# A change to a kernel

A Trainium2 kernel in raw Bass. Each change is traced through the code before it is run; then its result is given, and at the end why.

## The inputs

The reference program's inputs, by name, type and shape:

~~~text
x: float32 [8, 256, 128]
ctx_1024: float32 [8, 64, 128]
L0_attn_W_Q: float32 [16, 64, 128]
L0_attn_W_K: float32 [16, 64, 128]
L0_attn_W_V: float32 [16, 64, 128]
L0_attn_W_O: float32 [16, 128, 64]
L0_xattn_Wq: float32 [128, 128]
L0_xattn_bq: float32 [128]
L0_xattn_Wk: float32 [128, 128]
L0_xattn_bk: float32 [128]
L0_xattn_Wv: float32 [128, 128]
L0_xattn_bv: float32 [128]
L0_xattn_Wo: float32 [128, 128]
L0_xattn_bo: float32 [128]
L0_ffn_router_w: float32 [128, 14]
L0_ffn_rms_w: float32 [14, 128]
L0_ffn_w1: float32 [14, 128, 256]
L0_ffn_w2: float32 [14, 256, 128]
L0_ffn_rms_w_s: float32 [2, 128]
L0_ffn_w1_s: float32 [2, 128, 256]
L0_ffn_w2_s: float32 [2, 256, 128]
L1_attn_W_q: float32 [512, 128]
L1_attn_W_k: float32 [512, 128]
L1_attn_W_v: float32 [128, 128]
L1_attn_W_alpha_w: float32 [512, 128]
L1_attn_W_alpha_b: float32 [512]
L1_attn_W_o: float32 [128, 128]
L1_xattn_Wq: float32 [128, 128]
L1_ffn_router_w: float32 [64, 128]
L1_ffn_e_bias: float32 [64]
L1_ffn_Wg: float32 [64, 128, 64]
L1_ffn_Wu: float32 [64, 128, 64]
L1_ffn_Wd: float32 [64, 64, 128]
L1_ffn_SWg: float32 [128, 128]
L1_ffn_SWu: float32 [128, 128]
L1_ffn_SWd: float32 [128, 128]
~~~

## The kernel

This version passes the check below. Parts that the changes do not touch are left out, as marked.

~~~python
import math
from contextlib import ExitStack
import numpy as np
import concourse.bass as bass
from concourse import mybir
from concourse.alu_op_type import AluOpType as ALU
ACT = mybir.ActivationFunctionType
AX = mybir.AxisListType
F32 = mybir.dt.float32
F32R = mybir.dt.float32r
I32 = mybir.dt.int32
U32 = mybir.dt.uint32
ds = bass.ds
B, S, D = 8, 256, 128
N = B * S
T = N // 128
SC = 64
CH = 512
NC_ = N // CH
# ... lines 20 to 22 left out
E0, E0R, HID = 16, 14, 256
H1 = 8
E1, I1, K1 = 64, 64, 8
NT = (2 * N + E0R * 127) // 128
RING = 4
# ... lines 28 to 32 left out
def decoder_program(nc, a, out):
# ... lines 34 to 39 left out
    COUNTS_ON = {
# ... lines 41 to 48 left out
        "hs_ready": ("s_ready", B * PAIRS + 1),
# ... lines 50 to 53 left out
        "yt_done": ("xh_done", B + 1),
        "hot_done": ("xl_done", B + 1),
# ... lines 56 to 60 left out
        "we_in": ("raw_in1", B * SPLITS // 4 * 16),
        "decay_out": ("split_out0", B * SPLITS // 4 * 16),
        "coef_out": ("split_out1", B * SPLITS // 4 * 16),
        "te_done": ("acc_free", B + 2),
        "tok_done": ("halves", 1),
        "pidx_done": ("sel2_done", 1),
# ... lines 67 to 73 stand in the diff
        "ys_out2": ("w_qk_in", 32),
        "ys_out3": ("l1_in", 16 * 7),
    }
    def sem(name):
        name = COUNTS_ON[name][0] if name in COUNTS_ON else name
        if name not in sems:
            sems[name] = ctx.enter_context(nc.semaphore(name))
        return sems[name]
    def on(name, n):
        return COUNTS_ON[name][1] + n
    def sb(name, shape, dt=F32, scope=ctx):
        return scope.enter_context(nc.sbuf_tensor(name, shape, dt))
    with ctx:
        PS = ctx.enter_context(nc.psum_tensor("PS", [128, 8 * CH], F32))
        def bank(n, w=CH, k=1):
            return PS[:, n * CH:n * CH + (k - 1) * CH + w]
        Xp = sb("Xp", [128, (B + 1) * S])
        X = Xp[:, S:].rearrange("p (t d) -> p t d", d=D)
# ... lines 92 to 166 left out
        WR = [sb(f"WR{k}", [128, 2 * HID], F32, sa) for k in range(2)]
        WS = [sb(f"WS{k}", [128, 4 * HID], F32R, sa) for k in range(2)]
# ... lines 169 to 175 left out
        sc = ExitStack()
        XS = sb("XS", [128, T, 128], F32, sc)
# ... lines 178 to 187 stand in the diff
        lm = sb("lm", [128, T], F32, sx)
        lz = sb("lz", [128, T], F32, sx)
# ... lines 190 to 193 left out
        chosen = sb("chosen", [128, E0R, T], F32, sx)
        upto = sb("upto", [128, E0R, T], F32, sx)
        pos = sb("pos", [128, E0R, T], F32, sx)
        posA = sb("posA", [128, E0R, T], F32, sx)
        posB = sb("posB", [128, E0R, T], F32, sx)
        over = sb("over", [128, E0R, T], F32, sx)
        ntile = sb("ntile", [128, E0R], F32, sx)
        ctile = sb("ctile", [128, E0R], F32, sx)
        stile = sb("stile", [128, E0R], F32, sx)
        pext = sb("pext", [128, 2, T], F32, sx)
        pslot = sb("pslot", [128, 2, T], F32, sx)
        jslot = sb("jslot", [128, 2, T], F32, sx)
        rslot = sb("rslot", [128, 2, T], F32, sx)
        te = sb("te", [128, NT], F32, sx)
        tei = sb("tei", [128, NT], I32, sx)
        tok = sb("tok", [128, NT], U32, sx)
        iota128 = sb("iota128", [128, 128], F32, sx)
        iotaJ = sb("iotaJ", [128, NT], F32, sx)
        iotaK = sb("iotaK", [128, T], F32, sx)
        tokid = sb("tokid", [128, T], F32, sx)
        notfirst = sb("notfirst", [128, E0R, T], F32, sx)
        below = sb("below", [128, 128], F32, sx)
        XG = [sb(f"XG{r}", [128, 128], F32, sx) for r in range(RING)]
        xTs = [sb(f"xTs{r}", [128, 128], F32, sx) for r in range(2)]
# ... lines 218 to 224 stand in the diff
        sc.close()
        sd = ExitStack()
# ... lines 227 to 293 left out
        FHL = sb("FHL", [128, 4, CH], F32R, sf)
        OT1 = U4[:, :, :].rearrange("p a c -> p (a c)")
# ... lines 296 to 302 stand in the diff
        SP_GROUPS = ((0, 8), (8, 12), (12, 16))
        decay = nc.dram_tensor("decay", (H1 * B, S), F32, kind="Internal").ap()
        coef = nc.dram_tensor("coef", (E1, N), F32, kind="Internal").ap()
        w12f = nc.dram_tensor("w12f", (E0, 128, 2 * HID), F32, kind="Internal").ap()
        xrows = nc.dram_tensor("xrows", (N, 128), F32, kind="Internal").ap()
        yrows = nc.dram_tensor("yrows", (NT * 128, 128), F32, kind="Internal").ap()
# ... lines 309 to 322 left out
            return brow[:, n * 128:n * 128 + 128].rearrange("p (o d) -> p o d", o=1).to_broadcast([128, w, 128])
        def cols(start, n):
# ... lines 325 to 332 stand in the diff
        def ln_stats(dve, n, c, src=None):
            for t in tiles(c):
                dve.bn_stats(st[:, t, :], src(t) if src else X[:, t, :]).then_inc(sem("ln_st"), 1)
            for t in tiles(c):
# ... lines 337 to 339 left out
        def ln_factors(pool, n, c):
            cc, k = slice(4 * c, 4 * c + 4), NC_ * n + c
            pool.wait_ge(sem("ln_mv"), k + 1)
            pool.tensor_scalar(ms[:, cc], mv[:, cc, 1], LN_EPS, None, ALU.add).then_inc(sem("ln_factor"), 1)
            pool.tensor_scalar(nm[:, cc], mv[:, cc, 0], -1.0, None, ALU.mult).then_inc(sem("ln_factor"), 1)
            pool.wait_ge(sem("ln_factor"), 4 * k + 2)
            pool.tensor_tensor(rs[:, cc], ms[:, cc], neghalf[:, cc], ALU.pow).then_inc(sem("ln_factor"), 1)
            pool.wait_ge(sem("ln_factor"), 4 * k + 3)
            pool.tensor_tensor(nb[:, cc], nm[:, cc], rs[:, cc], ALU.mult).then_inc(sem("ln_factor"), 1)
        def ln_norm(act, n, c, src=None):
            act.wait_ge(sem("ln_factor"), 4 * (NC_ * n + c) + 4)
            for t in tiles(c):
                act.activation(X[:, t, :], src(t) if src else X[:, t, :], ACT.Identity, scale=rs[:, t:t + 1],
                               bias=nb[:, t:t + 1]).then_inc(sem("ln_x"), 1)
        def ln_transpose(pe, n, c, src=None, ready=None):
            for t in tiles(c):
                pe.wait_ge(sem(ready or "ln_x"), t + 1 if ready else T * n + t + 1)
                last = pe.transpose(ln_bank(n, c)[:, t % 4 * 128:t % 4 * 128 + 128], (src or X)[:, t, :], ident[:, :])
            last.then_inc(sem("ln_T"), 1)
        def ln_bank(n, c):
            return bank(c % 2 if n == 2 else c)
        def ln_hi(act, n, c):
            act.wait_ge(sem("ln_T"), NC_ * n + c + 1)
            act.activation(XTh[:, c * CH:c * CH + CH], ln_bank(n, c), ACT.Copy).then_inc(sem("ln_hi"), 1)
        def ln_lo(dve, n, c):
            dve.wait_ge(sem("ln_hi"), NC_ * n + c + 1)
            dve.tensor_tensor(XTl[:, c * CH:c * CH + CH], ln_bank(n, c), XTh[:, c * CH:c * CH + CH].bitcast(F32),
                              ALU.subtract).then_inc(sem("ln_lo"), 1)
# ... lines 368 to 377 left out
        slot_xT, slot_h, slot_hT, slot_y = bank(4, 128), bank(5, HID), bank(6, HID), bank(7, 128)
# ... lines 379 to 385 left out
        def _(sp):
# ... lines 387 to 393 left out
            sp.dma_start(X, a["x"]).then_inc(sem("x_in"), 16)
# ... lines 395 to 405 left out
            def split_out(i, m):
# ... lines 407 to 409 left out
                else:
                    sp.dma_start(flat(w12f, i * 4 + q), WS[m % 2][:, 0:2 * HID].bitcast(F32)).then_inc(sem(f"split_out{m % 2}"), 16)
# ... lines 412 to 420 left out
                sp.wait_ge(sem("split_done"), i * SPLITS + SPLITS + 2)
                split_out(i, SPLITS - 1)
# ... lines 423 to 429 stand in the diff
                             XS[:, 4 * c:4 * c + 4, :]).then_inc(sem("xs_out"), 16)
            for j in range(NT):
                sp.wait_ge(sem("yt_done"), on("yt_done", j + 1))
                sp.dma_start(yrows[j * 128:j * 128 + 128, :], Y[j % RING][:, :]).then_inc(sem(f"ys_out{j % RING}"), 16)
# ... lines 434 to 473 left out
            for c in range(NC_):
                sp.wait_ge(sem("ln_x"), 5 * T + 4 * c + 4)
                sp.dma_start(out[:, 4 * c:4 * c + 4, :], X[:, 4 * c:4 * c + 4, :]).then_inc(sem("out_done"), 16)
            sp.wait_ge(sem("out_done"), 16 * NC_)
        @block.gpsimd
        def _(pool):
# ... lines 480 to 518 left out
            def split_step(i, k):
# ... lines 520 to 527 left out
                elif r == 2:
                    pool.wait_ge(sem(f"split_out{m % 2}"), i * SPLITS // 2 * 16 + m // 2 * 16)
                    pool.tensor_tensor(WS[m % 2][:, 0:HID].bitcast(F32), WR[m % 2][:, 0:HID],
                                       rw[:, cols(i * 4 + q, 1)].to_broadcast([128, HID]), ALU.mult).then_inc(sem("w_rounded"), 1)
                else:
                    pool.tensor_copy(WS[m % 2][:, HID:2 * HID].bitcast(F32), WR[m % 2][:, HID:]).then_inc(sem("split_done"), 1)
# ... lines 534 to 546 left out
            pool.iota(iotaJ[:, :], [[1, NT]], base=0, channel_multiplier=0, allow_small_or_imprecise_dtypes=True).then_inc(sem("route_consts"), 1)
            pool.iota(iotaK[:, :], [[128, T]], base=0, channel_multiplier=0, allow_small_or_imprecise_dtypes=True).then_inc(sem("route_consts"), 1)
            pool.iota(tokid[:, :], [[128, T]], base=0, channel_multiplier=1, allow_small_or_imprecise_dtypes=True).then_inc(sem("route_consts"), 1)
# ... lines 550 to 557 left out
            for c in range(NC_):
                cc = slice(c * CH, c * CH + CH)
                pool.wait_ge(sem("q_elu"), 2 * c + 2)
                pool.tensor_tensor(SQ[:, cc], Q[:, cc], Q[:, cc], ALU.mult).then_inc(sem("q_sq"), 1)
            for c in range(NC_):
                cc = slice(4 * c, 4 * c + 4)
                ln_factors(pool, 1, c)
# ... lines 565 to 571 left out
            pool.wait_ge(sem("tok_done"), on("tok_done", 1))
            pool.wait_ge(sem("xs_out"), on("xs_out", 16 * NC_))
            for j in range(NT):
                if j >= RING:
# ... lines 576 to 592 stand in the diff
                pool.tensor_tensor(ZR[:, t, :], ZR[:, t, :], ZA[:, t, :], ALU.add).then_inc(sem("z_sp"), 1)
            pool.memset(mb[:, 0:1], -BIG).then_inc(sem("d_init"), 1)
# ... lines 595 to 597 left out
            pool.wait_ge(sem("vp_done"), 2 * NC_)
            for k in range(2):
                pool.memset(gb[k][:, :].rearrange("p (h t) -> p h t", h=H1)[:, :, 0:1], 0.0).then_inc(sem("signed_done"), 1)
            for g in range(B):
                if g in (5, 7):
                    ln_factors(pool, 3, (g - 5) // 2)
# ... lines 604 to 611 left out
            for c in (2, 3):
                ln_factors(pool, 3, c)
# ... lines 614 to 674 left out
        def _(act):
            act.wait_ge(sem("ctx_dve"), CTX_DVE["ck_biased"])
            act.activation(ce[:, :, :], ck[:, :, :], ACT.Exp).then_inc(sem("ctx_act"), 1)
            act.activation(wqh[:, :], wx[:, 3, :], ACT.Copy).then_inc(sem("ctx_act"), 1)
            for n in range(8):
                act.wait_ge(sem("fold"), n + 1)
                dst = (NVh if n < 4 else Mh)[:, n % 4 * CH:n % 4 * CH + CH]
                act.activation(dst, fold_bank(n), ACT.Copy, scale=1.0 if n < 4 else -1.0 / math.sqrt(DH)).then_inc(sem("fold_hi"), 1)
            def split_x(b, slot):
                act.activation(xh[slot][:, :], xall[:, ds(b * S, S)] if not isinstance(b, int) else xall[:, b * S:b * S + S],
                               ACT.Copy).then_inc(sem("xh_done"), 1)
# ... lines 686 to 690 left out
            for b in range(B):
                src = bank(2 + b % 2)[:, b // 2 * 128:b // 2 * 128 + 128]
                act.activation(G2[:, b, :], src, ACT.Copy, scale=kn[:, b:b + 1]).then_inc(sem("ctx_act"), 1)
# ... lines 694 to 701 left out
            with act.Fori(0, B // 2) as i:
                for k in range(STEPS):
                    g = i * STEPS + k
                    act.wait_ge(sem("u_ready"), g + 1)
                    act.activation(Uh[:, :], UB, ACT.Copy).then_inc(sem("u_hi"), 1)
# ... lines 707 to 709 left out
                    act.activation(VO[:, t, 4 * q4:4 * q4 + 4, :], UB, ACT.Copy).then_inc(sem("vo_done"), 1)
# ... lines 711 to 714 left out
            for c in range(NC_):
                act.wait_ge(sem("q_pe"), c + 1)
                act.activation(EQ[:, c * CH:c * CH + CH], bank(4 + c), ACT.Exp, bias=bq[:, 0:1]).then_inc(sem("q_act"), 1)
            for c in range(NC_):
                act.wait_ge(sem("q_pe"), NC_ + c + 1)
                act.activation(RQ[:, c * CH:c * CH + CH], bank(c), ACT.Ln, scale=float(DX)).then_inc(sem("q_act"), 1)
            for c in range(NC_):
                act.wait_ge(sem("q_act"), NC_ + c + 1)
                act.activation(RQ[:, c * CH:c * CH + CH], RQ[:, c * CH:c * CH + CH], ACT.Exp, scale=-0.5).then_inc(sem("q_act"), 1)
            def norm_and_scale(c):
                ln_norm(act, 1, c)
                act.wait_ge(sem("rms"), 4 * c + 4)
                for t in tiles(c):
                    act.wait_ge(sem("ln_x"), T + t + 1)
                    act.activation(XS[:, t, :], X[:, t, :], ACT.Copy, scale=rs2[:, t:t + 1]).then_inc(sem("xs_done"), 1)
            def scaled_T(c):
                act.wait_ge(sem("ln_T"), NC_ + c + 1)
                act.activation(XTs[:, c * CH:c * CH + CH], bank(c), ACT.Copy).then_inc(sem("ln_hi"), 1)
            in_turn(norm_and_scale, scaled_T, 1)
            for n in range(16):
                act.wait_ge(sem("up_ready"), n + 1)
# ... lines 736 to 741 stand in the diff
                    act.wait_ge(sem("ht_ready"), on("ht_ready", j - 1))
                act.activation(hS[j % 2][:, :], slot_h, ACT.Silu).then_inc(sem("hs_done"), 1)
            def slot_out(j):
# ... lines 745 to 758 stand in the diff
                    slot_out(i - 3)
            def query_and_decay(t):
# ... lines 761 to 763 left out
                act.activation(QS[:, t % 2, :], bank(4 + t % 2), ACT.Copy).then_inc(sem("qs_done"), 1)
# ... lines 765 to 767 left out
                act.activation(ZA[:, t, :], ZA[:, t, :], ACT.Exp, scale=-1.0).then_inc(sem("z_exp"), 1)
            ln_norm(act, 2, 0)
            ln_hi(act, 2, 0)
# ... lines 771 to 779 stand in the diff
                    act.activation(ZA[:, t, :], ZA[:, t, :], ACT.Ln, bias=1.0).then_inc(sem("z_ln"), 1)
            act.wait_ge(sem("ctx_pe"), CTX_PE["ke_ready"])
            act.activation(kTe[:, :], bank(4), ACT.Copy).then_inc(sem("ctx_act"), 1)
            act.wait_ge(sem("ctx_pe"), CTX_PE["ve_ready"])
            act.activation(vE[:, :, :], bank(6, CH, 2)[0:64, :].rearrange("p (b d) -> p b d", b=B), ACT.Copy).then_inc(sem("ctx_act"), 1)
            act.wait_ge(sem("ctx_pe"), CTX_PE["kk_ready"])
            act.activation(KK[:, :], bank(5), ACT.Copy, scale=1.0 / math.sqrt(D)).then_inc(sem("ctx_act"), 1)
            act.wait_ge(sem("ea_arg"), 1)
            act.activation(ea[:, :], ea[:, :], ACT.Exp).then_inc(sem("e_ab"), 1)
            act.activation(eb[:, :], eb[:, :], ACT.Exp).then_inc(sem("e_ab"), 1)
            def head_selector(b, slot):
                src = (sel2[:, ds(b, 64)] if not isinstance(b, int) else sel2[:, b:b + 64]).bitcast(F32)
                act.activation(dsel[slot][:, :, :], src.rearrange("p (h k) -> p h k", k=B)[:, :, 0:1].to_broadcast([128, H1, 128]),
                               ACT.Copy).then_inc(sem("dsel_done"), 1)
            def state_out(b):
                act.wait_ge(sem("y1_done"), b + 1)
                act.activation(X[:, 2 * b:2 * b + 2, :], y_bank(b).rearrange("p (t d) -> p t d", t=2), ACT.Copy).then_inc(sem("y_out"), 1)
# ... lines 797 to 821 left out
            for c in range(NC_):
                act.wait_ge(sem("ln_T"), 3 * NC_ + c + 1)
                act.activation(XTf[:, c * CH:c * CH + CH], bank(c), ACT.Copy).then_inc(sem("ln_hi"), 1)
            for h in range(2):
                act.wait_ge(sem("es_step"), 6 + 2 * h)
                act.activation(SE[:, 8 * h:8 * h + 8, :], SE[:, 8 * h:8 * h + 8, :], ACT.Exp).then_inc(sem("e_act"), 1)
            for c in range(NC_):
                act.wait_ge(sem("e_pe"), c + 1)
                act.activation(PE_T[:, c * CH:c * CH + CH], bank(c)[0:64, :], ACT.Copy).then_inc(sem("e_act"), 1)
            in_turn(lambda c: ln_norm(act, 4, c), lambda c: ln_hi(act, 4, c), 1)
            for c in range(NC_):
                act.wait_ge(sem("router_T"), c + 1)
                act.activation(FL[:, c * CH:c * CH + CH], bank(4 + c)[0:64, :], ACT.Copy).then_inc(sem("router_out"), 1)
                if c % 2:
                    h = c // 2
                    act.wait_ge(sem("logits_T"), NC_ + h + 1)
                    act.activation(SCo[:, 8 * h:8 * h + 8, :], bank(4 + h).rearrange("p (t e) -> p t e", e=E1), ACT.Exp,
                                   scale=-1.0).then_inc(sem("f_exp"), 1)
            for c in range(NC_):
# ... lines 841 to 844 left out
                for k in EARLY[c]:
# ... lines 846 to 850 left out
                    act.activation(U4[:, k % 4, :], bank(5), ACT.Copy).then_inc(sem("ft_done"), 1)
# ... lines 852 to 854 left out
                act.activation(FHH[:, c % 2, :], FH[:, c % 2, :], ACT.Copy).then_inc(sem("sh_hh"), 1)
            for h in range(2):
                act.wait_ge(sem("f_step"), F_STEPS - 1 + h)
                act.activation(GI1[:, 8 * h:8 * h + 8, 0:64], FM[:, 8 * h:8 * h + 8, :], ACT.Copy).then_inc(sem("f_hi"), 1)
            for c in range(NC_):
                act.wait_ge(sem("gates_T"), c + 1)
                act.activation(SELT1[:, c * CH:c * CH + CH], bank(4 + c), ACT.Copy).then_inc(sem("gates_out"), 1)
            for c in range(NC_):
                act.wait_ge(sem("gates_T"), NC_ + c + 1)
                act.activation(FL[:, c * CH:c * CH + CH], bank(4 + c % 3)[0:64, :], ACT.Copy).then_inc(sem("coef_T"), 1)
            def round_f(U, k):
                act.wait_ge(sem("fh_done"), U + 1)
                act.activation(FHH[:, (k - 1) % 4, :], FH[:, (k - 1) % 4, :], ACT.Copy).then_inc(sem("fhh_done"), 1)
# ... lines 868 to 879 left out
            for c in range(NC_):
                act.activation(OT1[:, c * CH:c * CH + CH], bank(c), ACT.Copy).then_inc(sem("sums_out"), 1)
# ... lines 882 to 884 left out
        def _(dve):
# ... lines 886 to 888 left out
            dve.tensor_reduce(halfones[:, :], ident[:, :].rearrange("p (a c) -> p a c", a=2), AX.X, ALU.add).then_inc(sem("halves"), 1)
# ... lines 890 to 905 left out
            dve.tensor_scalar(kn[:, :], bank(2, B), float(S), None, ALU.mult).then_inc(sem("ctx_dve"), 1)
# ... lines 907 to 914 left out
            def split_x(b, slot):
                dve.tensor_tensor(xl[slot][:, :], xall[:, ds(b * S, S)] if not isinstance(b, int) else xall[:, b * S:b * S + S],
                                  xh[slot][:, :].bitcast(F32), ALU.subtract).then_inc(sem("xl_done"), 1)
# ... lines 918 to 928 left out
            dve.tensor_copy(wrh[:, 0:E0R], wr_in[:, :]).then_inc(sem("ctx_dve"), 1)
            dve.wait_ge(sem("ctx_dve"), CTX_DVE["wr_split"] - 1)
            dve.tensor_tensor(wrl[:, 0:E0R], wr_in[:, :], wrh[:, 0:E0R].bitcast(F32), ALU.subtract).then_inc(sem("ctx_dve"), 1)
            dve.wait_ge(sem("x_in"), 16)
            def mask_and_max(g, k):
# ... lines 934 to 936 left out
                for q in range(4):
                    c, w = piece(q)
                    dve.tensor_tensor_reduce(out=P[:, slot, c:c + w], in0=scores(par, q), in1=cmask[:, 256 - w:256],
                                             scale=1.0, scalar=3e38, op0=ALU.add, op1=ALU.min,
# ... lines 941 to 978 left out
            for c in range(NC_):
                cc = slice(c * CH, c * CH + CH)
                dve.wait_ge(sem("q_act"), c + 1)
                dve.tensor_scalar(EQ[:, cc], EQ[:, cc], 1.0, -1.0, ALU.min, ALU.add).then_inc(sem("q_elu"), 1)
                dve.wait_ge(sem("q_elu"), 2 * c + 1)
                dve.scalar_tensor_tensor(Q[:, cc], bank(4 + c), bq[:, 0:1], EQ[:, cc], ALU.add, ALU.max).then_inc(sem("q_elu"), 1)
# ... lines 985 to 1001 left out
            for c in range(NC_):
# ... lines 1003 to 1005 left out
                dve.tensor_tensor(Q[:, cc], Q[:, cc], RQ[:, cc], ALU.mult).then_inc(sem("q_done"), 1)
            for c in range(NC_):
                dve.wait_ge(sem("ln_T"), c + 1)
                dve.tensor_tensor(X[:, 4 * c:4 * c + 4, :], X[:, 4 * c:4 * c + 4, :], bias(2, 4), ALU.add).then_inc(sem("bo_added"), 1)
# ... lines 1010 to 1021 left out
            def after_last():
                dve.wait_ge(sem("g_step"), steps[0])
            def done(instruction):
                instruction.then_inc(sem("g_step"), 1)
                steps[0] += 1
            by_tile = lambda x: x.rearrange("p e t -> p t e")
            bt = lambda v, w: v.rearrange("p (t o) -> p t o", o=1).to_broadcast([128, T, w])
            be = lambda v: v.rearrange("p (e o) -> p e o", o=1).to_broadcast([128, E0R, T])
            def choose(c):
# ... lines 1031 to 1044 left out
                dve.tensor_scalar(by_tile(chosen[:, :, cc]), RP[:, cc, 0:E0R], 2.9e38, None, ALU.is_ge).then_inc(sem("chosen_done"), 1)
# ... lines 1046 to 1063 left out
            done(dve.scalar_tensor_tensor(pos[:, :, :], be(stile[:, :]), 128.0, pos[:, :, :], ALU.mult, ALU.add))
            after_last()
            done(dve.scalar_tensor_tensor(posA[:, :, :], chosen[:, :, :], -FAR, pos[:, :, :], ALU.mult, ALU.add))
            after_last()
            done(dve.tensor_reduce(pext[:, 0, :], by_tile(posA[:, :, :]), AX.X, ALU.min))
            done(dve.scalar_tensor_tensor(posB[:, :, :], chosen[:, :, :], FAR, pos[:, :, :], ALU.mult, ALU.add))
            after_last()
            done(dve.tensor_reduce(pext[:, 1, :], by_tile(posB[:, :, :]), AX.X, ALU.max))
            after_last()
            done(dve.tensor_scalar(pslot[:, 0, :], pext[:, 0, :], FAR, None, ALU.add))
            done(dve.tensor_scalar(pslot[:, 1, :], pext[:, 1, :], -FAR, None, ALU.add))
            after_last()
            done(dve.tensor_scalar(jslot[:, :, :], pslot[:, :, :], 1.0 / 128, -63.5 / 128, ALU.mult, ALU.add))
            after_last()
            done(dve.tensor_scalar(jslot[:, :, :], jslot[:, :, :], ROUND, None, ALU.add))
            after_last()
            done(dve.tensor_scalar(jslot[:, :, :], jslot[:, :, :], -ROUND, None, ALU.add))
            after_last()
            done(dve.scalar_tensor_tensor(rslot[:, :, :], jslot[:, :, :], -128.0, pslot[:, :, :], ALU.mult, ALU.add))
            row = lambda x, w: x.rearrange("p (o w) -> p o w", o=1).to_broadcast([128, T, w])
# ... lines 1084 to 1090 stand in the diff
                    dve.tensor_tensor(eqP[:, s, tt, :], row(iota128[:, :], 128)[:, tt, :], bt(rslot[:, s, :], 128)[:, tt, :],
                                      ALU.is_equal).then_inc(sem("hot_done"), 1)
            done(dve.tensor_tensor(cmpJ[:, :, :], iotaJ[:, :].rearrange("p (j o) -> p j o", o=1).to_broadcast([128, NT, E0R]),
                                   ctile[:, :].rearrange("p (o e) -> p o e", o=1).to_broadcast([128, NT, E0R]), ALU.is_ge))
# ... lines 1095 to 1104 stand in the diff
                    done(dve.tensor_tensor(Lg[:, :, :], G20[:, :, 0:E0R], M8[:, :, 0:1].to_broadcast([128, T, E0R]), ALU.subtract))
                elif n == 1:
                    after_last()
                    dve.wait_ge(sem("lm_done"), on("lm_done", 1))
                    dve.tensor_tensor(Lg[:, :, :], Lg[:, :, :], bt(lm[:, :], E0R), ALU.mult).then_inc(sem("lg_sub"), 1)
                elif n == 2:
                    dve.wait_ge(sem("lg_exp"), 1)
                    done(dve.tensor_reduce(lm[:, :], Lg[:, :, :], AX.X, ALU.add))
                elif n == 3:
                    after_last()
                    done(dve.reciprocal(lz[:, :], lm[:, :]))
                elif n == 4:
                    after_last()
                    done(dve.tensor_tensor(Lg[:, :, :], Lg[:, :, :], bt(lz[:, :], E0R), ALU.mult))
                elif n == 5:
                    after_last()
                    done(dve.tensor_tensor(Lg[:, :, :], Lg[:, :, :], by_tile(chosen[:, :, :]), ALU.mult))
                elif n == 6:
                    after_last()
                    done(dve.tensor_reduce(lm[:, :], Lg[:, :, :], AX.X, ALU.add))
                elif n == 7:
                    after_last()
                    done(dve.tensor_scalar(lm[:, :], lm[:, :], 1e-9, None, ALU.add))
                elif n == 8:
                    after_last()
                    done(dve.reciprocal(lz[:, :], lm[:, :]))
                elif n == 9:
                    after_last()
                    done(dve.tensor_tensor(Lg[:, :, :], Lg[:, :, :], bt(lz[:, :], E0R), ALU.mult))
                else:
                    s, n = (n - 10) // 3, (n - 10) % 3
                    after_last()
                    if n == 0:
                        done(dve.tensor_tensor(eqE[:, :, :], by_tile((posA, posB)[s][:, :, :]), bt(pext[:, s, :], E0R), ALU.is_equal))
                    elif n == 1:
# ... lines 1140 to 1145 stand in the diff
                    if i >= 2:
                        dve.wait_ge(sem("hs_ready"), on("hs_ready", i - 1))
                    dve.tensor_copy(xTs[i % 2][:, :], slot_xT).then_inc(sem("xt_done"), 1)
                if i >= 2:
# ... lines 1150 to 1152 left out
                    dve.tensor_copy(hTs[i % 2][:, :], slot_hT).then_inc(sem("ht_done"), 1)
                if 4 <= i < 4 + NC_:
# ... lines 1155 to 1175 stand in the diff
                dve.tensor_reduce(ABs[:, 0, first:end, :].rearrange("p t h -> p (t h)"),
                                  ZR[:, first:end, :].rearrange("p t (h d) -> p (t h) d", h=H1), AX.X, ALU.add).then_inc(sem("ab_sums"), 1)
            def signed_values(c):
                cc = slice(c * CH, c * CH + CH)
                dve.wait_ge(sem("dv_ready"), c + 1)
# ... lines 1181 to 1190 stand in the diff
                dve.wait_ge(sem("z_abs"), t + 1)
# ... lines 1192 to 1204 stand in the diff
            for n, scale in ((1, 1.0 / math.sqrt(64)), (0, -1.0)):
                src = ABs[:, n, :, :].rearrange("p (b r) h -> p r h b", r=2)
                for r in range(2):
                    dve.tensor_scalar(ABt[:, r, n, :, :], src[:, r, :, :], scale, None, ALU.mult).then_inc(sem("ab_placed"), 1)
# ... lines 1209 to 1257 left out
            def state_stats(b):
                dve.wait_ge(sem("y_out"), b + 1)
                for t in (2 * b, 2 * b + 1):
                    dve.bn_stats(st[:, t, :], X[:, t, :]).then_inc(sem("ln_st"), 1)
# ... lines 1262 to 1286 left out
            def row_reduce(h, after, op):
                tt = slice(8 * h, 8 * h + 8)
                dve.wait_ge(sem("es_step"), after)
                dve.tensor_reduce(em[:, tt], SE[:, tt, :], AX.X, op).then_inc(sem("es_step"), 1)
# ... lines 1291 to 1404 left out
        def _(pe):
# ... lines 1406 to 1461 left out
            def weighted_sums(g, k, turn=None):
# ... lines 1463 to 1466 left out
                for h in range(2):
                    for dst, blk, half in ((0, 0, 0), (128, 1, 0), (128, 2, 1)):
                        first = p == 0 and h == 0 and dst == 0
                        last = pe.matmul(OB[:, dst:dst + 128], PT[:, par, h, blk * 128:blk * 128 + 128],
                                         VO[:, half, 2 * p + h, :], start=first, stop=(p == PAIRS - 1 and h == 1),
                                         skip_group_check=True)
# ... lines 1473 to 1476 left out
            with pe.Fori(0, B // 2) as i:
                for k in range(STEPS):
                    g = i * STEPS + k
                    b = k // PAIRS
                    if k % PAIRS == 0:
                        pe.wait_ge(sem("xl_done"), i * 2 + b + 1)
# ... lines 1483 to 1501 left out
            def project_query(c):
                cc = slice(c * CH, c * CH + CH)
                pe.wait_ge(sem("ln_lo"), c + 1)
# ... lines 1505 to 1510 left out
            for c in range(NC_):
                pe.wait_ge(sem("q_done"), c + 1)
                for t in tiles(c):
# ... lines 1514 to 1516 left out
            def gate_logits(c):
                pe.wait_ge(sem("ln_hi"), NC_ + c + 1)
                pe.wait_ge(sem("x_added"), c + 1)
                for t in tiles(c):
                    last = pe.matmul(bank(4 + c)[:, t % 4 * E0R:t % 4 * E0R + E0R], XTs[:, t * 128:t * 128 + 128], wr_in[:, :], start=True, stop=True)
                last.then_inc(sem("logits_T"), 1)
            pe.wait_ge(sem("wr_in"), 16)
            in_turn(lambda c: ln_transpose(pe, 1, c, XS, "xs_done"), gate_logits, 1)
            def residual():
                for t in range(T):
                    pe.matmul(bank(t // 4)[:, t % 4 * 128:t % 4 * 128 + 128], X[:, t, :], ident[:, :],
                              start=t % 4 == 0, stop=True, skip_group_check=True)
            def shared_up(n):
                e, c, m = n // 8, n // 2 % 4, n % 2
                if n >= 2:
# ... lines 1532 to 1543 stand in the diff
                pe.wait_ge(sem("route_consts"), on("route_consts", 8))
                every = chosen[:, :, :].rearrange("p e t -> p (e t)")
                pe.matmul(RANK, below[:, :], every, start=True, stop=True)
                pe.matmul(TOTAL, ones[:, :], every, start=True, stop=True).then_inc(sem("rank_ready"), 1)
            def slot_tokens(g):
# ... lines 1549 to 1559 stand in the diff
                if n >= 2:
                    shared_out(n - 2)
                if n == RANKS_AT:
                    ranks()
                if n in HOT_AT:
                    slot_tokens(HOT_AT.index(n))
            def gather_T(j):
                pe.wait_ge(sem(f"xg_in{j % RING}"), j // RING * 16 + 16)
                if j:
                    pe.wait_ge(sem("xt_done"), on("xt_done", j))
                else:
# ... lines 1571 to 1610 stand in the diff
                        last = pe.transpose(bank(i - 2)[:, t % 4 * 128:t % 4 * 128 + 128], OT[:, t * 128:t * 128 + 128], ident[:, :])
                    last.then_inc(sem("sums_T"), 1)
            pe.wait_ge(sem("l1_split"), 5)
            ln_transpose(pe, 2, 0)
            for t in range(T):
                p, tok_cols = t % 2, slice(t * 128, t * 128 + 128)
                pe.wait_ge(sem("ln_lo"), NC_ + t // 4 + 1)
                for n, b0, what, free in ((0, 4, "dq_ready", "qs_done"), (2, 6, "dz_ready", "z_pos"), (1, 2, "dk_ready", "pr_done")):
                    if t >= 2:
                        pe.wait_ge(sem(free), t - 1)
                    w = slice(n * CH, n * CH + CH)
# ... lines 1622 to 1635 stand in the diff
            pe.matmul(bank(4), wqe[:, 0, :], ctxT[:, :], start=True, stop=True).then_inc(sem("ctx_pe"), 1)
            pe.wait_ge(sem("z_pos"), T)
# ... lines 1638 to 1650 left out
            pe.wait_ge(sem("vp_done"), 2 * NC_)
# ... lines 1652 to 1727 left out
            def router_logits(c):
                cc = slice(c * CH, c * CH + CH)
                pe.wait_ge(sem("ln_lo"), 2 * NC_ + c + 1)
# ... lines 1731 to 1830 left out
def host_layout(v):
    f = np.ascontiguousarray
    x, c = v["x"].reshape(N, D), v["ctx_1024"].reshape(B * SC, D)
    tiles = lambda m: m.reshape(-1, 128, m.shape[-1]).transpose(1, 0, 2)
# ... lines 1835 to 1864 left out
~~~

## The check

Each version is built for the chip and then run in the instruction-level simulator with its race detector on. The run must end, and the outputs must be finite and agree with the reference within bounds. A version can fail by a data race, a semaphore race, a deadlock, NaN or inf, wrong values, a read of memory that it has not written, or a refusal by the build. The simulator fills memory that was never written with NaN and refuses most reads of bytes that still belong to an earlier tile. The race detector takes semaphore waits and drains, with what follows from them, as order. Queue order serves between TensorE's matmuls and transposes, except in the row-tile case below; on another engine it does not order a compute instruction's write after an earlier compute instruction's read, whatever the distance. It also counts as data races, when nothing orders them, two engines on one PSUM bank and 32-partition quadrant, reads included; two matmuls from different row tiles of one tiling mode into one bank and quadrant; and two Pool instructions in which different Q7 cores both read or both write the same 16 partitions, the cores being counted from each operand's start partition. A wait on an engine's compute instruction covers its earlier compute instructions. Most reads of SBUF or PSUM bytes last written under another tensor's name are refused, padding included.

## Change 1, to the kernel above

~~~diff
--- before.py
+++ after.py
@@ -67,7 +67,12 @@
         "pos_step": ("zeroed", 4),
         "lm_done": ("w_rounded", B // 2 * SPLITS),
         "shared_added": ("bo_added", 4),
-        "combined": ("q_elu", 8),
+        "ya_in0": ("xg_in0", (NT + 3) // RING * 16),
+        "ya_in1": ("xg_in1", (NT + 2) // RING * 16),
+        "ya_in2": ("xg_in2", (NT + 1) // RING * 16),
+        "ya_in3": ("xg_in3", NT // RING * 16),
+        "gslot_done": ("q_done", 4),
+        "gated_hot": ("xl_done", B + 1 + 4),
         "rank_ready": ("consts", 8),
         "ys_out0": ("ctx_in", 64),
         "ys_out1": ("w_vo_in", 32),
@@ -178,10 +183,14 @@
         XTs = sb("XTs", [128, N], F32, sc)
         Hf = sb("Hf", [128, 4, CH], F32, sc)
         OT = sb("OT", [128, N], F32, sc)
-        WE = sb("WE", [128, E0, 2 * HID], F32, sc)
+        WS0 = sb("WSh", [128, E0 - E0R, 2 * HID], F32, sc)
+        W1E = sb("W1E", [128, E0R * HID], F32, sc)
+        W2E = sb("W2E", [128, E0R * HID], F32, sc)
         sx = ExitStack()
         eqP = sb("eqP", [128, 2, T, 128], F32, sx)
         eqJ = sb("eqJ", [128, 2, T, NT], F32, sx)
+        idJ = sb("idJ", [128, 2, T, NT], F32, sx)
+        gslot = sb("gslot", [128, NT], F32, sx)
         cmpJ = sb("cmpJ", [128, NT, E0R], F32, sx)
         Lg = sb("Lg", [128, T, E0R], F32, sx)
         eqE = sb("eqE", [128, T, E0R], F32, sx)
@@ -218,7 +227,6 @@
         hS = [sb(f"hS{r}", [128, HID], F32, sx) for r in range(2)]
         hTs = [sb(f"hTs{r}", [128, HID], F32, sx) for r in range(2)]
         Y = [sb(f"Y{r}", [128, 128], F32, sx) for r in range(RING)]
-        YG = sb("YG", [128, 2, T, 128], F32, sx)
         pidx = sb("pidx", [128, 2, T], U32, sx)
         gAB = sb("gAB", [128, 2, T], F32, sx)
         sx.close()
@@ -296,7 +304,7 @@
         GW = [GI1[:, :, :].rearrange("p t d -> p (t d)").bitcast(F32), sb("GW", [128, N], F32, sf)]
         sf.close()
         NEG = -3e38
-        SLOT_TOK = bank(7)[:, 256:256 + NT]
+        SLOT_TOK, SLOT_GATE = bank(7)[:, 256:256 + NT], bank(7)[:, 384:384 + NT]
         RANK, TOTAL = bank(6)[:, 0:E0R * T], bank(6)[:, 256:256 + E0R * T]
         EARLY = ((0, 1, 2, 3), (4, 5), (6, 7), ())
         F_STEPS, F_RECIP, F_GROUPS = 40, 2, 23
@@ -325,8 +333,8 @@
             return slice(start, start + n) if isinstance(start, int) else ds(start, n)
         def sum_bank(t):
             return bank(4 + t // 4)[:, t % 4 * 128:t % 4 * 128 + 128]
-        GATES_EXP = 6
-        RANKS_AT, HOT_AT = 2, (7, 8, 9, 10)
+        GATES_EXP = 9
+        RANKS_AT, HOT_AT = 0, (5, 6, 8, 9)
         STEPS = 2 * PAIRS
         def tiles(c):
             return range(4 * c, 4 * c + 4)
@@ -423,7 +431,10 @@
             sp.wait_ge(sem("acc_free"), B + 2)
             for s in range(2):
                 sp.wait_ge(sem(f"split_out{s}"), B // 2 * SPLITS // 2 * 16)
-            sp.dma_start(WE[:, :, :], w12f.rearrange("e p n -> p e n")).then_inc(sem("we_in"), 16)
+            sp.dma_start(WS0[:, :, :], w12f[0:E0 - E0R, :, :].rearrange("e p n -> p e n")).then_inc(sem("we_in"), 16)
+            routed = w12f[E0 - E0R:, :, :].rearrange("e p n -> p e n")
+            sp.dma_start(W1E[:, :].rearrange("p (e n) -> p e n", n=HID), routed[:, :, 0:HID]).then_inc(sem("we_in"), 16)
+            sp.dma_start(W2E[:, :].rearrange("p (e n) -> p e n", n=HID), routed[:, :, HID:]).then_inc(sem("we_in"), 16)
             for c in range(NC_):
                 sp.wait_ge(sem("xs_done"), 4 * c + 4)
                 sp.dma_start(xrows.rearrange("(t p) d -> p t d", p=128)[:, 4 * c:4 * c + 4, :],
@@ -576,17 +587,21 @@
                     pool.wait_ge(sem("xt_ready"), on("xt_ready", j - RING + 1))
                 pool.indirect_dma_start(out=XG[j % RING][:, :], out_offset=None, in_=xrows,
                                         in_offset=bass.IndirectOffsetOnAxis(ap=tok[:, j:j + 1], axis=0)).then_inc(sem(f"xg_in{j % RING}"), 16)
-            def rows_back(t):
-                for s in range(2):
-                    pool.indirect_dma_start(out=YG[:, s, t, :], out_offset=None, in_=yrows,
-                                            in_offset=bass.IndirectOffsetOnAxis(ap=pidx[:, s, t:t + 1], axis=0)).then_inc(sem(f"yg_in{t // 4}"), 16)
+            def rows_back(s, c):
+                for t in tiles(c):
+                    pool.indirect_dma_start(out=X[:, t, :], out_offset=None, in_=yrows, compute_op=ALU.add,
+                                            in_offset=bass.IndirectOffsetOnAxis(ap=pidx[:, s, t:t + 1], axis=0)).then_inc(sem(f"y{'ab'[s]}_in{c}"), 16)
             pool.wait_ge(sem("pidx_done"), on("pidx_done", 1))
+            pool.wait_ge(sem("shared_added"), on("shared_added", NC_))
             for r in range(RING):
                 pool.wait_ge(sem(f"ys_out{r}"), on(f"ys_out{r}", (NT - r + RING - 1) // RING * 16))
-            for t in range(T):
-                rows_back(t)
-                if t in (5, 9, 13, 15):
-                    ln_factors(pool, 2, (t - 4) // 4 if t < 15 else 3)
+            for c in range(NC_):
+                rows_back(0, c)
+                if c:
+                    ln_factors(pool, 2, c - 1)
+                pool.wait_ge(sem(f"ya_in{c}"), on(f"ya_in{c}", 64))
+                rows_back(1, c)
+            ln_factors(pool, 2, NC_ - 1)
             for t in range(T):
                 pool.wait_ge(sem("z_ln"), t + 1)
                 pool.wait_ge(sem("z_pos"), t + 1)
@@ -736,6 +751,10 @@
                 if n >= 4:
                     act.wait_ge(sem("down_done"), n - 3)
                 act.activation(Hf[:, n % 4, :], bank(4 + n % 2), ACT.Silu).then_inc(sem("sg_done"), 1)
+                if n == GATES_EXP:
+                    act.wait_ge(sem("lg_sub"), 1)
+                    act.activation(Lg[:, :, :], Lg[:, :, :], ACT.Exp).then_inc(sem("lg_exp"), 1)
+            act.wait_ge(sem("gslot_done"), on("gslot_done", 1))
             def slot_silu(j):
                 act.wait_ge(sem("hs_ready"), on("hs_ready", j + 1))
                 if j >= 2:
@@ -745,14 +764,11 @@
                 act.wait_ge(sem("yt_ready"), on("yt_ready", j + 1))
                 if j >= RING:
                     act.wait_ge(sem(f"ys_out{j % RING}"), on(f"ys_out{j % RING}", j // RING * 16))
-                act.activation(Y[j % RING][:, :], slot_y, ACT.Copy).then_inc(sem("yt_done"), 1)
+                act.activation(Y[j % RING][:, :], slot_y, ACT.Copy, scale=gslot[:, j:j + 1]).then_inc(sem("yt_done"), 1)
             for i in range(NT + 3):
                 if i < NC_:
                     act.wait_ge(sem("down_done"), 16)
                     act.activation(OT[:, i * CH:i * CH + CH], bank(i), ACT.Copy).then_inc(sem("sums_out"), 1)
-                if i == GATES_EXP:
-                    act.wait_ge(sem("lg_sub"), 1)
-                    act.activation(Lg[:, :, :], Lg[:, :, :], ACT.Exp).then_inc(sem("lg_exp"), 1)
                 if 1 <= i < NT + 1:
                     slot_silu(i - 1)
                 if i >= 3:
@@ -771,9 +787,9 @@
             for first, end in SP_GROUPS:
                 for t in range(first, end):
                     query_and_decay(t)
+                    if t % 4 == 1 and t < T - 4:
+                        ln_norm(act, 2, t // 4 + 1)
                     if t % 4 == 2 and t < T - 4:
-                        ln_norm(act, 2, t // 4 + 1)
-                    if t % 4 == 3 and t < T - 4:
                         ln_hi(act, 2, t // 4 + 1)
                 for t in range(first, end):
                     act.wait_ge(sem("z_exp"), t + 1)
@@ -1084,7 +1100,7 @@
             for s in range(2):
                 done(dve.tensor_tensor(eqJ[:, s, :, :], row(iotaJ[:, :], NT), bt(jslot[:, s, :], NT), ALU.is_equal))
                 after_last()
-                done(dve.tensor_tensor(eqJ[:, s, :, :], eqJ[:, s, :, :], bt(tokid[:, :], NT), ALU.mult))
+                done(dve.tensor_tensor(idJ[:, s, :, :], eqJ[:, s, :, :], bt(tokid[:, :], NT), ALU.mult))
                 after_last()
                 for h in range(2):
                     tt = slice(8 * h, 8 * h + 8)
@@ -1095,10 +1111,7 @@
             after_last()
             done(dve.tensor_reduce(te[:, :], cmpJ[:, :, :], AX.X, ALU.add))
             after_last()
-            dve.tensor_scalar(tei[:, :], te[:, :], float(E0R - 1), float(E0 - E0R), ALU.min, ALU.add).then_inc(sem("te_done"), 1)
-            dve.wait_ge(sem("tok_ready"), 1)
-            dve.tensor_copy(tok[:, :], SLOT_TOK).then_inc(sem("tok_done"), 1)
-            dve.tensor_copy(pidx[:, :, :], pslot[:, :, :]).then_inc(sem("pidx_done"), 1)
+            dve.tensor_scalar(tei[:, :], te[:, :], float(E0R - 1), float(HID), ALU.min, ALU.mult).then_inc(sem("te_done"), 1)
             def gates_step(n):
                 if n == 0:
                     dve.reciprocal(lm[:, :], rs2[:, :]).then_inc(sem("lm_done"), 1)
@@ -1140,6 +1153,18 @@
                         done(dve.tensor_tensor(eqE[:, :, :], eqE[:, :, :], Lg[:, :, :], ALU.mult))
                     else:
                         done(dve.tensor_reduce(gAB[:, s, :], eqE[:, :, :], AX.X, ALU.add))
+            for n in range(2):
+                gates_step(n)
+            dve.wait_ge(sem("tok_ready"), 1)
+            dve.tensor_copy(tok[:, :], SLOT_TOK).then_inc(sem("tok_done"), 1)
+            dve.tensor_copy(pidx[:, :, :], pslot[:, :, :]).then_inc(sem("pidx_done"), 1)
+            for n in range(2, 16):
+                gates_step(n)
+            after_last()
+            for s in range(2):
+                dve.tensor_tensor(eqJ[:, s, :, :], eqJ[:, s, :, :], bt(gAB[:, s, :], NT), ALU.mult).then_inc(sem("gated_hot"), 1)
+            dve.wait_ge(sem("gates_ready"), 1)
+            dve.tensor_copy(gslot[:, :], SLOT_GATE).then_inc(sem("gslot_done"), 1)
             for i in range(NT + 2):
                 if i < NT:
                     dve.wait_ge(sem("xt_ready"), on("xt_ready", i + 1))
@@ -1155,21 +1180,8 @@
                     dve.wait_ge(sem("sums_T"), i - 3)
                     x = Xp[:, S + (i - 4) * CH:S + (i - 4) * CH + CH]
                     dve.tensor_tensor(x, x, bank(i - 4), ALU.add).then_inc(sem("shared_added"), 1)
-                if i in (1, 2):
-                    gates_step(i - 1)
-                if 10 <= i < 24:
-                    gates_step(i - 8)
-            def combine(c):
-                dve.wait_ge(sem(f"yg_in{c}"), 128)
-                dve.wait_ge(sem("shared_added"), on("shared_added", NC_))
-                after_last()
-                for s in range(2):
-                    for t in tiles(c):
-                        if s:
-                            dve.wait_ge(sem("combined"), on("combined", 8 * c + t % 4 + 1))
-                        dve.scalar_tensor_tensor(X[:, t, :], YG[:, s, t, :], gAB[:, s, t:t + 1], X[:, t, :],
-                                                 ALU.mult, ALU.add).then_inc(sem("combined"), 1)
-                dve.wait_ge(sem("combined"), on("combined", 8 * c + 8))
+            def combined_stats(c):
+                dve.wait_ge(sem(f"yb_in{c}"), 64)
                 ln_stats(dve, 2, c)
             def softplus_sums(first, end):
                 dve.wait_ge(sem("z_sp"), end)
@@ -1181,10 +1193,12 @@
                 dve.tensor_scalar(VS[:, cc], bank(c % 2), 0.0, 2 * EPS, ALU.is_ge, ALU.mult).then_inc(sem("vp_done"), 1)
                 dve.wait_ge(sem("vp_done"), 2 * c + 1)
                 dve.scalar_tensor_tensor(VP[:, cc], bank(c % 2), EPS, VS[:, cc], ALU.subtract, ALU.add).then_inc(sem("vp_done"), 1)
-            combine(0)
+            combined_stats(0)
             ln_lo(dve, 2, 0)
             for t in range(T):
                 p = t % 2
+                if t % 4 == 0 and t < T - 4:
+                    combined_stats(t // 4 + 1)
                 dve.wait_ge(sem("qs_done"), t + 1)
                 dve.wait_ge(sem("dk_ready"), t + 1)
                 dve.tensor_tensor(PR[:, p, :], bank(2 + p), QS[:, p, :], ALU.mult).then_inc(sem("pr_done"), 1)
@@ -1192,13 +1206,14 @@
                 dve.tensor_scalar(ZR[:, t, :], bank(6 + p), 0.0, None, ALU.max).then_inc(sem("z_pos"), 1)
                 dve.wait_ge(sem("pr_done"), t + 1)
                 dve.tensor_reduce(ABs[:, 1, t, :], PR[:, p, :].rearrange("p (h d) -> p h d", h=H1), AX.X, ALU.add).then_inc(sem("b_sum"), 1)
-                if t % 4 == 1 and t < T - 4:
-                    combine(t // 4 + 1)
+                if t % 4 == 2 and t < T - 4:
+                    ln_lo(dve, 2, t // 4 + 1)
                 if t % 4 == 3:
-                    if t < T - 4:
-                        ln_lo(dve, 2, t // 4 + 1)
                     signed_values(t // 4)
-            for t in range(0, T, 2):
+                if t == T - 2:
+                    softplus_sums(0, 2)
+                    softplus_sums(2, 4)
+            for t in range(4, T, 2):
                 softplus_sums(t, t + 2)
             dve.wait_ge(sem("b_sum"), T)
             dve.wait_ge(sem("ab_sums"), T // 2)
@@ -1532,12 +1547,12 @@
                     pe.wait_ge(sem("sg_done"), n - 1)
                 else:
                     pe.wait_ge(sem("chosen_done"), on("chosen_done", n + 1))
-                pe.matmul(bank(4 + m), WE[:, e, m * 128:m * 128 + 128], XTs[:, c * CH:c * CH + CH],
+                pe.matmul(bank(4 + m), WS0[:, e, m * 128:m * 128 + 128], XTs[:, c * CH:c * CH + CH],
                           start=True, stop=True).then_inc(sem("up_ready"), 1)
             def shared_out(n):
                 e, c, m = n // 8, n // 2 % 4, n % 2
                 pe.wait_ge(sem("sg_done"), n + 1)
-                pe.matmul(bank(c), WE[:, e, HID + m * 128:HID + m * 128 + 128], Hf[:, n % 4, :],
+                pe.matmul(bank(c), WS0[:, e, HID + m * 128:HID + m * 128 + 128], Hf[:, n % 4, :],
                           start=n < 8 and m == 0, stop=n >= 8 and m == 1, skip_group_check=True).then_inc(sem("down_done"), 1)
             def ranks():
                 pe.wait_ge(sem("chosen_done"), on("chosen_done", NC_))
@@ -1549,11 +1564,11 @@
                 pe.wait_ge(sem("hot_done"), on("hot_done", g + 1))
                 s, h = g // 2, g % 2
                 for t in range(8 * h, 8 * h + 8):
-                    last = pe.matmul(SLOT_TOK, eqP[:, s, t, :], eqJ[:, s, t, :], start=g == 0 and t == 0,
+                    last = pe.matmul(SLOT_TOK, eqP[:, s, t, :], idJ[:, s, t, :], start=g == 0 and t == 0,
                                      stop=g == 3 and t == T - 1, skip_group_check=True)
                 if g == 3:
                     last.then_inc(sem("tok_ready"), 1)
-            pe.wait_ge(sem("we_in"), on("we_in", 16))
+            pe.wait_ge(sem("we_in"), on("we_in", 48))
             for n in range(16 + 2):
                 if n < 16:
                     shared_up(n)
@@ -1571,40 +1586,45 @@
                     pe.wait_ge(sem("sg_done"), 16)
                 pe.transpose(slot_xT, XG[j % RING][:, :], ident[:, :]).then_inc(sem("xt_ready"), 1)
             def expert_of(j):
-                return pe.value_load(tei[0:1, j:j + 1], min_val=E0 - E0R, max_val=E0 - 1)
-            def slot_up(j):
-                e = expert_of(j)
+                return pe.value_load(tei[0:1, j:j + 1], min_val=0, max_val=(E0R - 1) * HID)
+            def slot_up(j, e):
                 pe.wait_ge(sem("xt_done"), on("xt_done", j + 1))
                 if j:
                     pe.wait_ge(sem("hs_done"), on("hs_done", j))
-                pe.matmul(slot_h, xTs[j % 2][:, :], WE[:, ds(e, 1), 0:HID].rearrange("p o n -> p (o n)"),
-                          start=True, stop=True).then_inc(sem("hs_ready"), 1)
+                pe.matmul(slot_h, xTs[j % 2][:, :], W1E[:, ds(e, HID)], start=True, stop=True).then_inc(sem("hs_ready"), 1)
             def hidden_T(j):
                 pe.wait_ge(sem("hs_done"), on("hs_done", j + 1))
                 if j:
                     pe.wait_ge(sem("ht_done"), on("ht_done", j))
                 pe.transpose(slot_hT[:, 0:128], hS[j % 2][:, 0:128], ident[:, :])
                 pe.transpose(slot_hT[:, 128:256], hS[j % 2][:, 128:256], ident[:, :]).then_inc(sem("ht_ready"), 1)
-            def slot_down(j):
-                e = expert_of(j)
+            def slot_down(j, e):
                 pe.wait_ge(sem("ht_done"), on("ht_done", j + 1))
                 if j:
                     pe.wait_ge(sem("yt_done"), on("yt_done", j))
                 for m in range(2):
-                    last = pe.matmul(slot_y, hTs[j % 2][:, m * 128:m * 128 + 128],
-                                     WE[:, ds(e, 1), HID + m * 128:HID + m * 128 + 128].rearrange("p o n -> p (o n)"),
-                                     start=m == 0, stop=m == 1)
+                    last = pe.matmul(slot_y, hTs[j % 2][:, m * 128:m * 128 + 128], W2E[:, ds(e + m * 128, 128)], start=m == 0, stop=m == 1)
                 last.then_inc(sem("yt_ready"), 1)
+            for s in range(2):
+                pe.wait_ge(sem("gated_hot"), on("gated_hot", s + 1))
+                for t in range(T):
+                    last = pe.matmul(SLOT_GATE, eqP[:, s, t, :], eqJ[:, s, t, :], start=s == 0 and t == 0,
+                                     stop=s == 1 and t == T - 1, skip_group_check=True)
+            last.then_inc(sem("gates_ready"), 1)
             pe.wait_ge(sem("te_done"), on("te_done", 1))
+            pe.wait_ge(sem("gslot_done"), on("gslot_done", 1))
+            experts = {}
             for i in range(NT + 3):
+                if 1 <= i < NT + 1:
+                    slot_up(i - 1, experts[i - 1])
                 if i < NT:
                     gather_T(i)
-                if 1 <= i < NT + 1:
-                    slot_up(i - 1)
                 if 2 <= i < NT + 2:
                     hidden_T(i - 2)
                 if i >= 3:
-                    slot_down(i - 3)
+                    slot_down(i - 3, experts.pop(i - 3))
+                if i < NT:
+                    experts[i] = expert_of(i)
                 if 2 <= i < 2 + NC_:
                     pe.wait_ge(sem("sums_out"), i - 1)
                     for t in tiles(i - 2):
@@ -1622,14 +1642,14 @@
                     if n == 2:
                         pe.matmul(bank(b0 + p), onesr[:, :], abr[:, :], start=True, stop=False)
                     mm3(bank(b0 + p), (XTh[:, tok_cols], XTl[:, tok_cols]), (wdh[:, w], wdl[:, w]), start=n < 2).then_inc(sem(what), 1)
+                if t % 4 == 2 and t < T - 4:
+                    if t > 4:
+                        pe.wait_ge(sem("vp_done"), t // 4 * 2)
+                    ln_transpose(pe, 2, t // 4 + 1)
                 if t % 4 == 3:
                     c = t // 4
                     cc = slice(c * CH, c * CH + CH)
                     w = slice(3 * CH, 3 * CH + 128)
-                    if c < NC_ - 1:
-                        if c >= 1:
-                            pe.wait_ge(sem("vp_done"), 2 * c)
-                        ln_transpose(pe, 2, c + 1)
                     mm3(bank(c % 2), (wdh[:, w], wdl[:, w]), (XTh[:, cc], XTl[:, cc])).then_inc(sem("dv_ready"), 1)
             pe.wait_ge(sem("l1_in"), 16 * 7)
             pe.wait_ge(sem("qs_done"), T)
~~~

### Trace

1. Hunks in order.
- Semaphore map: `combined` goes. `ya_in0..3` ride on `xg_in0..3`, `gslot_done` on `q_done`, `gated_hot` on `xl_done`.
- SBUF: `WE` splits into `WS0`, `W1E`, `W2E`; `idJ` and `gslot` are added; `YG` goes.
- PSUM: `SLOT_GATE` is bank 7, columns 384 on. `GATES_EXP`, `RANKS_AT` and `HOT_AT` move.
- SP: three weight DMAs on `we_in`.
- Pool: yrows gathers accumulate straight into `X`.
- ACT: `Lg` Exp moves into the shared loop; Y is scaled by `gslot`; `ln_norm` and `ln_hi` come one tile earlier.
- DVE: `idJ` is separate, `tei` is scaled, gates run before the slot loop, and `combine` becomes `combined_stats`. `ln_lo` and the first softplus sums move.
- PE: `idJ`, gate matmuls, `experts` values, `slot_up` before `gather_T`, and an earlier transpose of phase 2.

2. Aliased counts. N=2048 and E0R=14, so NT=(4096+1778)//128=45. Gathers on `xg_in0` are j=0,4..44, twelve; base (48//4)*16=192 agrees. The others have eleven, and 47//4, 46//4, 45//4 all give 11. `hot_done` adds four to `xl_done` over B+1, and `gated_hot` starts at B+5. `q_done` has four increments from its loop, so `gslot_done` starts at 4. The ya DMAs start only after every `ys_out`, hence after all PE waits on `xg_in`; no earlier wait can be met by them. Map entries left out cannot be checked for a base on these names.

3. Weights. Could a slice be misplaced? Routed experts are `w12f[2:]`, 14 of them, so each half holds 14*256=3584 columns. `tei` = min(te,13)*256, at most 3328; `ds(e, HID)` ends at 3584, and `ds(e + m * 128, 128)` ends at 3584. The old index added 2, which the slice now absorbs. PE waits for 48 from three 16-increment DMAs, the full count.

4. Start of routing. `ranks()` at n=0 waits for all four `chosen_done`, so DVE has finished with the logits of banks 4 to 7. Shared matmuls use banks 4, 5 and 0 to 3. `slot_tokens` at n=5,6,8,9 waits for `hot_done` 1 to 4, which DVE emits after `rank_ready`. No PE step here needs the gates. ACT at n=9 waits `lg_sub`; DVE makes it in `gates_step(1)`, ahead of its `tok_ready` wait. DVE step 2 waits `lg_exp`, which needs from PE `up_ready` 10 and `down_done` 6; PE issues both before the n=9 token work. No cycle.

5. Gate matmuls. `eqJ` is now kept as the one-hot, and `idJ` carries token ids to PE. Steps 2 to 15 cover both s values and end in `after_last()`, so `gAB` is complete before the in-place multiply. PE no longer reads the unscaled `eqJ`, so no read collides with that write. The product gives slot (r, j) the gate of its token, and unused slots get zero. Y row j*128+r times `gslot[r, j]` equals the old combination by linearity.

6. Bank 7. `SLOT_GATE` spans 384 to 429, inside 512. Its `start` clears bits for the whole bank, as the Trainium skill page on PSUM states, but `SLOT_TOK` is already finished and data are kept. Can PE write while DVE copies `SLOT_TOK`? PE first waits `gated_hot`, incremented on DVE after the tok copy, and that wait covers earlier DVE work. DVE reads the gates after `gates_ready`; PE enters the slot loop, including `slot_y` in bank 7, after `gslot_done`. ACT waits `gslot_done` before using it as a scale. Closed on both sides.

7. Slot loop. At i, `slot_up(i-1)` needs `xt_done` i, from DVE trip i-1, which needs `gather_T(i-1)` of the previous PE trip and `hs_ready` i-2. It needs `hs_done` i-1, from ACT silu i-2, which needs `slot_up(i-2)` and `hidden_T(i-4)`. All precede it. First trip: i=0 loads experts[0]. Last: i=47 pops experts[44]. A middle trip holds about four values; how the builder manages their registers is not printed.

8. Accumulating gathers. Pool waits `shared_added` NC_, so DVE's additions into `X` are complete. Within chunk c, s=0 covers four distinct tiles; `ya_in` 64 is the full count before s=1 touches them. Accumulation is issued by Pool, the software path the Trainium skill page on DMA assigns to it. The page warns of lost updates beside another access; the 64 wait removes that. Destination rows are distinct partitions. DVE waits `yb_in` 64, then reads; ACT writes `X` only after `ln_factor`, which follows `ln_mv`.

9. Phase 2 deadlock test. Pool c=1 waits for stats(0), which DVE does on `yb_in0`. Pool c=2 waits for stats(1): DVE at t=0, needing `yb_in1`, issued at c=1. Pool c=3 waits for stats(2) at DVE t=4, needing `yb_in2`, issued at c=2. ACT `ln_norm` for chunk 2 at t=5 gets factors from c=3. DVE reaches t=4 after `ln_lo` chunk 1 at t=2, fed by PE's transpose after its t=2 matmuls and ACT's norm at t=1. Stats(3) at t=8 feeds ACT t=9. It runs forward.

10. Banks 0 and 1. t=2: chunk 1 transposes into bank 1, whose shared sums were read before `shared_added`. t=6: chunk 2 goes to bank 0 after `vp_done` 2, when `signed_values(0)` has read it. t=10: chunk 3 goes to bank 1 after `vp_done` 4. The dv matmuls at t=7, 11, 15 overwrite transposes whose `ln_lo` PE awaited at t=4, 8, 12. The two early softplus calls at t=14 need `z_sp` 4, independent of tile 14; the total is 2+6=8 `ab_sums`.

11. Space and aliasing. `YG` frees 16384 B while `idJ` takes 5760 and `gslot` 180, so size is no concern. `pidx` moves down about 10 KiB while later-scope tensors may already be written during `rows_back`. Those tensors' declarations are left out, so no overlap can be shown.

12. Forecast: a pass. The riskiest new access is the second accumulating DMA into `X`, closed by `pool.wait_ge(sem(f"ya_in{c}"), on(f"ya_in{c}", 64))`. What remains is the shifted `pidx` address and register handling for the held expert values.

Verdict before the run: it passes the check (chance of passing: 77 in 100).

### Result

The version passed the check.

## Why change 1 passed

A near version deadlocked:

~~~text
DeadlockException: Deadlock detected!
simulate(): machine quiescent with 22 timeline(s) still parked — deadlock:
  core 0 I-1329: parked on SemWait { wait: SyncWait { sync_type: semaphore, id: 165, ant_name: Some("ab_placed"), wait_mode: sem_ge_imm, wait_value: Some(4), wait_reg: None }, receive_overhead_ns: 8 }
  core 0 I-2630: parked on SemWait { wait: SyncWait { sync_type: semaphore, id: 213, ant_name: Some("ea_arg"), wait_mode: sem_ge_imm, wait_value: Some(1), wait_reg: None }, receive_overhead_ns: 8 }
[cut]
~~~

From that version to this one:

~~~diff
--- before.py
+++ after.py
@@ -1212,5 +1212,6 @@
                     signed_values(t // 4)
                 if t == T - 2:
-                    softplus_sums(0, 4)
+                    softplus_sums(0, 2)
+                    softplus_sums(2, 4)
             for t in range(4, T, 2):
                 softplus_sums(t, t + 2)
~~~

The passing version is kept alive by a count. `softplus_sums` ends in one `then_inc(sem("ab_sums"), 1)` per call, however many tiles it reduces. DVE later executes `dve.wait_ge(sem("ab_sums"), T // 2)`, which is 8 with T=16.

The version splits its early work as `softplus_sums(0, 2)` and `softplus_sums(2, 4)`. The loop `range(4, T, 2)` adds six calls, so 2 + 6 = 8 and the wait is met.

The near version had the single call `softplus_sums(0, 4)`. It reduces the same tiles and writes the same part of `ABs`, but yields 1 + 6 = 7 increments. DVE then stops at the wait for 8, before the four `tensor_scalar` operations that increment `ab_placed`. The message fits: I-1329 is parked on `ab_placed` at 4. I-2630 is parked on `ea_arg` at 1, which ACT needs before `ea` and `eb`. The printed part does not show the DVE wait itself, so that link is likely, though the differing lines leave no other source.

The deciding rule comes from the code: the calls must number T // 2. The early calls themselves are safe to reach: they need `z_sp` 4, whose logs belong to the first group (0, 8), already past by t=14.

The trace in hindsight. The forecast was right. Step 10 decided it: "the total is 2+6=8 `ab_sums`" matches `T // 2` and is exactly what the near version missed, though the step did not quote the consuming wait.

Step 7 is false in "A middle trip holds about four values": `slot_down` pops i-3 before `experts[i] = expert_of(i)`, so i, i-1 and i-2 are held, three at most.

Step 11 left the shifted `pidx` address open because declarations are left out, and step 2 rested partly on unprinted map entries. The pass settles these and the register doubt for this check only; nothing is shown for a chip.

To carry over. When calls that each increment a semaphore once are merged, split or moved, recount the calls against the fixed threshold of the later wait, even if the tiles covered stay the same.
